# # Causal masking of the layer-1 attention scores moved from TensorE to VectorE, with a new hand-over semaphore

A Trainium2 kernel in raw Bass, reviewed for correctness before it was run.

## The reference

~~~python
import numpy as np
import jax
import jax.numpy as jnp
def _softmax(x, axis=-1):
    return jax.nn.softmax(x, axis=axis)
def _gelu(x):
    return jax.nn.gelu(x, approximate=True)
def _silu(x):
    return jax.nn.silu(x)
def _sigmoid(x):
    return jax.nn.sigmoid(x)
def _layernorm(x, axis=-1, eps=1e-05):
    m = jnp.mean(x, axis=axis, keepdims=True)
    v = jnp.var(x, axis=axis, keepdims=True)
    return (x - m) / jnp.sqrt(v + eps)
def _scatter_add(tgt, idx, src, axis=0):
    return tgt.at[idx].add(src)
def _segment_sum(src, seg, n):
    return jax.ops.segment_sum(src, seg, n)
kernel_name = 'mk_vit_tower_postln_d1_tok_img768_r4_76e0e3'
def setup_inputs(seed: int=0):
    np.random.seed(seed)
    _w = jnp.asarray
    def _rec_inputs():
        import jax
        import jax.numpy as jnp
        _rk = jax.random.key(seed)
        x = -9.25966e-05 + 0.999892 * jax.random.normal(jax.random.fold_in(_rk, 1), (64, 3, 112, 112), jnp.float32)
        return x
    x = _rec_inputs()
    def _L0_tok_setup():
        import jax, jax.numpy as jnp
        import numpy as np
        PATCH = 16
        EMBED = 192
        key = jax.random.key(seed)
        k1, k2 = jax.random.split(key)
        x = jax.random.normal(k1, (64, 3, 128, 96), dtype=jnp.float32)
        W = jax.random.normal(k2, (EMBED, 3 * PATCH * PATCH), dtype=jnp.float32) * (1.0 / np.sqrt(3 * PATCH * PATCH))
        return {'x': x, 'W': W}
    _L0_tok_all = _L0_tok_setup()
    _L0_tok_in = {k: v for k, v in _L0_tok_all.items() if k in ('W',)}
    del _L0_tok_all
    def _L0_attn_setup():
        import jax, jax.numpy as jnp
        import numpy as np
        N_HEAD = 12
        key = jax.random.key(seed)
        ks = jax.random.split(key, 6)
        B, T, C = (8, 256, 192)
        x = jax.random.normal(ks[0], (B, T, C), dtype=jnp.float32)
        w_attn = jax.random.normal(ks[1], (C, 3 * C), dtype=jnp.float32) * 0.02
        b_attn = jnp.zeros((3 * C,), dtype=jnp.float32)
        w_proj = jax.random.normal(ks[2], (C, C), dtype=jnp.float32) * 0.02
        b_proj = jnp.zeros((C,), dtype=jnp.float32)
        rel_emb = jax.random.normal(ks[3], (2 * 256 - 1, C // N_HEAD), dtype=jnp.float32) * 0.02
        return {'x': x, 'w_attn': w_attn, 'b_attn': b_attn, 'w_proj': w_proj, 'b_proj': b_proj, 'rel_emb': rel_emb}
    _L0_attn_all = _L0_attn_setup()
    _L0_attn_in = {k: v for k, v in _L0_attn_all.items() if k in ('w_attn', 'b_attn', 'w_proj', 'b_proj', 'rel_emb')}
    del _L0_attn_all
    def _L0_ffn_setup():
        import jax, jax.numpy as jnp
        import numpy as np
        DIM = 192
        NUM_HEADS = 12
        HEAD_DIM = DIM // NUM_HEADS
        SCALE = HEAD_DIM ** (-0.5)
        NUM_EXPERTS = 8
        RANK = 16
        ALPHA = 32
        TOPK = 2
        SCALING = ALPHA / RANK
        B, S = (8, 256)
        key = jax.random.key(seed)
        ks = jax.random.split(key, 12)
        d, e, r = (DIM, NUM_EXPERTS, RANK)
        inp = {'x': jax.random.normal(ks[0], (B, S, d), jnp.float32), 'Wg': jax.random.normal(ks[1], (e, d), jnp.float32) * 0.02, 'bg': jax.random.normal(ks[2], (e,), jnp.float32) * 0.02, 'Wqkv': jax.random.normal(ks[3], (3 * d, d), jnp.float32) * 0.02, 'bqkv': jax.random.normal(ks[4], (3 * d,), jnp.float32) * 0.02, 'Wproj': jax.random.normal(ks[5], (d, d), jnp.float32) * 0.02, 'bproj': jax.random.normal(ks[6], (d,), jnp.float32) * 0.02, 'A': jax.random.normal(ks[7], (e, r, d), jnp.float32) * 0.05, 'ba': jax.random.normal(ks[8], (e, r), jnp.float32) * 0.02, 'Bm': jax.random.normal(ks[9], (e, 3 * d, r), jnp.float32) * 0.05, 'bb': jax.random.normal(ks[10], (e, 3 * d), jnp.float32) * 0.02}
        return inp
    _L0_ffn_all = _L0_ffn_setup()
    _L0_ffn_in = {k: v for k, v in _L0_ffn_all.items() if k in ('Wg', 'bg', 'Wqkv', 'bqkv', 'Wproj', 'bproj', 'A', 'ba', 'Bm', 'bb')}
    del _L0_ffn_all
    return {'x': x, 'L0_tok_W': _L0_tok_in['W'], 'L0_attn_w_attn': _L0_attn_in['w_attn'], 'L0_attn_b_attn': _L0_attn_in['b_attn'], 'L0_attn_w_proj': _L0_attn_in['w_proj'], 'L0_attn_b_proj': _L0_attn_in['b_proj'], 'L0_attn_rel_emb': _L0_attn_in['rel_emb'], 'L0_ffn_Wg': _L0_ffn_in['Wg'], 'L0_ffn_bg': _L0_ffn_in['bg'], 'L0_ffn_Wqkv': _L0_ffn_in['Wqkv'], 'L0_ffn_bqkv': _L0_ffn_in['bqkv'], 'L0_ffn_Wproj': _L0_ffn_in['Wproj'], 'L0_ffn_bproj': _L0_ffn_in['bproj'], 'L0_ffn_A': _L0_ffn_in['A'], 'L0_ffn_ba': _L0_ffn_in['ba'], 'L0_ffn_Bm': _L0_ffn_in['Bm'], 'L0_ffn_bb': _L0_ffn_in['bb']}
def reference(x, L0_tok_W, L0_attn_w_attn, L0_attn_b_attn, L0_attn_w_proj, L0_attn_b_proj, L0_attn_rel_emb, L0_ffn_Wg, L0_ffn_bg, L0_ffn_Wqkv, L0_ffn_bqkv, L0_ffn_Wproj, L0_ffn_bproj, L0_ffn_A, L0_ffn_ba, L0_ffn_Bm, L0_ffn_bb):
    import jax
    import jax.numpy as jnp
    def _L0_tok_ref(x, W):
        import jax, jax.numpy as jnp
        import numpy as np
        PATCH = 16
        EMBED = 192
        B, C, H, Wd = x.shape
        p = PATCH
        hp, wp = (H // p, Wd // p)
        patches = x.reshape(B, C, hp, p, wp, p).transpose(0, 1, 2, 4, 3, 5)
        patches = patches.reshape(B, C, hp * wp, p, p).transpose(0, 2, 1, 3, 4)
        patches = patches.reshape(B, hp * wp, C * p * p)
        return jnp.einsum('bnd,ed->bne', patches, W)
    def _L0_attn_ref(x, w_attn, b_attn, w_proj, b_proj, rel_emb):
        import jax, jax.numpy as jnp
        import numpy as np
        N_HEAD = 12
        b, t, c = x.shape
        h = N_HEAD
        d = c // h
        scale = d ** (-0.5)
        qkv = x @ w_attn + b_attn
        q, k, v = jnp.split(qkv, 3, axis=-1)
        split_heads = lambda z: z.reshape(b, t, h, d).transpose(0, 2, 1, 3)
        q, k, v = map(split_heads, (q, k, v))
        q = q * scale
        scores = jnp.einsum('bhid,bhjd->bhij', q, k)
        rel = rel_emb[:t]
        rel = jnp.concatenate([jnp.zeros_like(rel[:1]), rel], axis=0)[:-1]
        scores = scores + jnp.einsum('bhid,jd->bhij', q, rel)
        causal = jnp.tril(jnp.ones((t, t), dtype=bool))
        scores = jnp.where(causal, scores, -jnp.inf)
        probs = jax.nn.softmax(scores, axis=-1)
        y = jnp.einsum('bhij,bhjd->bhid', probs, v)
        y = y.transpose(0, 2, 1, 3).reshape(b, t, c)
        return y @ w_proj + b_proj
    def _L0_ffn_ref(x, Wg, bg, Wqkv, bqkv, Wproj, bproj, A, ba, Bm, bb):
        import jax, jax.numpy as jnp
        import numpy as np
        DIM = 192
        NUM_HEADS = 12
        HEAD_DIM = DIM // NUM_HEADS
        SCALE = HEAD_DIM ** (-0.5)
        NUM_EXPERTS = 8
        RANK = 16
        ALPHA = 32
        TOPK = 2
        SCALING = ALPHA / RANK
        B, S = (8, 256)
        b, s, d = x.shape
        t = b * s
        xf = x.reshape(t, d)
        probs = jax.nn.softmax(xf @ Wg.T + bg, axis=-1)
        top_w, top_idx = jax.lax.top_k(probs, TOPK)
        combine = jnp.zeros((t, NUM_EXPERTS), x.dtype).at[jnp.arange(t)[:, None], top_idx].add(top_w)
        h = jnp.einsum('td,erd->ter', xf, A) + ba
        hw = h * combine[:, :, None]
        delta = jnp.einsum('ter,eor->to', hw, Bm) + combine @ bb
        delta = delta * SCALING
        qkv = xf @ Wqkv.T + bqkv + delta
        qkv = qkv.reshape(b, s, 3, NUM_HEADS, HEAD_DIM)
        qkv = jnp.transpose(qkv, (2, 0, 3, 1, 4))
        q, k, v = (qkv[0], qkv[1], qkv[2])
        attn = jax.nn.softmax(jnp.einsum('bhsd,bhtd->bhst', q, k) * SCALE, axis=-1)
        out = jnp.einsum('bhst,bhtd->bhsd', attn, v)
        out = jnp.transpose(out, (0, 2, 1, 3)).reshape(b, s, d)
        return out @ Wproj.T + bproj
    h = _L0_tok_ref(x, L0_tok_W)
    h = _layernorm(h + _L0_attn_ref(h, L0_attn_w_attn, L0_attn_b_attn, L0_attn_w_proj, L0_attn_b_proj, L0_attn_rel_emb), axis=-1)
    h = _layernorm(h + _L0_ffn_ref(h, L0_ffn_Wg, L0_ffn_bg, L0_ffn_Wqkv, L0_ffn_bqkv, L0_ffn_Wproj, L0_ffn_bproj, L0_ffn_A, L0_ffn_ba, L0_ffn_Bm, L0_ffn_bb), axis=-1)
    return h
_drawn_inputs = setup_inputs
def setup_inputs(seed=0):
    import zlib
    import numpy as np
    out = dict(_drawn_inputs(seed))
    spreads = {'L0_attn_b_attn': (0.0, 0.267), 'L0_attn_b_proj': (0.0, 0.1)}
    factors = {'L0_attn_rel_emb': 8.0,
     'L0_ffn_Wg': 8.0,
     'L0_ffn_bg': 8.0,
     'L0_ffn_Wqkv': 3.971,
     'L0_ffn_bqkv': 8.0,
     'L0_ffn_Wproj': 3.498,
     'L0_ffn_bproj': 21.832,
     'L0_ffn_A': 8.0,
     'L0_ffn_ba': 8.0,
     'L0_ffn_Bm': 8.0,
     'L0_ffn_bb': 8.0}
    for name, (base, spread) in spreads.items():
        noise = np.random.default_rng([zlib.crc32(name.encode()), seed]).standard_normal(out[name].shape)
        drawn = base * np.exp(spread * noise) if base else spread * noise
        out[name] = jnp.asarray(drawn.astype(out[name].dtype))
    for name, factor in factors.items():
        out[name] = (out[name] * factor).astype(out[name].dtype)
    return out
~~~

## The kernel before

This version passed the check below.

~~~python
from contextlib import ExitStack
import concourse.bass as bass
from concourse import mybir
F32 = mybir.dt.float32
BF16 = mybir.dt.bfloat16
U32 = mybir.dt.uint32
ALU = mybir.AluOpType
ACT = mybir.ActivationFunctionType
AX = mybir.AxisListType
S = 49
T = 2 * S
TILES = 32
TOK = TILES * T
NB = 128
BLOCKS = (TOK + NB - 1) // NB
E = 192
C = 96
H = 12
KX = 6
NE = 8
R = 16
ER = NE * R
PB = 64
PP = PB + S
HB = 3
HB2 = 8
TAIL = 64 + S + 1
RING = 6 * T
LEAD = 8
XS = 5
OS = 3
VR = 6
VB = 4
SCALE = 0.25
LORA_SCALE = 2.0
EPS = 1e-5
NEG = -1e30
POS = 4 * NB
V0 = 384
def first_token(b):
    return NB * b
def tokens(b):
    return min(NB, TOK - NB * b)
def last_tile(b):
    return (NB * b + tokens(b) - 1) // T
def first_use(b):
    return max(0, -(-(NB * b - T + 1) // T))
def block_of(t):
    return (T * t + T - 1) // NB
CHAINS = [(1, t) for t in range(LEAD)]
for j in range(TILES - LEAD):
    CHAINS += [(2, j), (1, LEAD + j)]
CHAINS += [(2, j) for j in range(TILES - LEAD, TILES)]
SLOT1 = [CHAINS.index((1, t)) for t in range(TILES)]
SLOT2 = [CHAINS.index((2, t)) for t in range(TILES)]
def by_slot(slots):
    return lambda n: [b for b in range(BLOCKS) if slots[b] == n]
START = [SLOT1[first_use(b)] for b in range(BLOCKS)]
DONE1 = [SLOT1[last_tile(b)] + (b == BLOCKS - 1) for b in range(BLOCKS)]
DONE2 = [SLOT2[last_tile(b)] + (b == BLOCKS - 1) for b in range(BLOCKS)]
FIRST = -3
SLOTS = max(DONE2) + 3
WORK = {n: 0.0 for n in range(-9, SLOTS)}
for n in range(len(CHAINS)):
    WORK[n] += 4
    WORK[n + 1] += 7
for b in range(BLOCKS):
    for n, work in ((DONE1[b] + 2, 4), (DONE1[b] + 3, 5), (DONE1[b] + 4, 2), (DONE2[b] + 2, 4)):
        WORK[n] += work
EMBED = [max(FIRST, n - 3) for n in START]
QKV1 = [max(FIRST + 1, n - 2) for n in START]
QKV2 = [max(DONE1[b] + 5, SLOT2[first_use(b)] - 2) for b in range(BLOCKS)]
PRODUCTS = ((EMBED, 13), (QKV1, 14), (QKV2, 19))
for slots, work in PRODUCTS:
    for n in slots:
        WORK[n] += work
def window(slots, b):
    if slots is EMBED:
        first, last = max(FIRST, START[b] - 8, QKV1[b] - 4), max(FIRST, QKV1[b] - 1)
    elif slots is QKV1:
        first, last = max(FIRST + 1, START[b] - 5, EMBED[b] + 1), max(FIRST + 1, START[b] - 2)
    else:
        first, last = DONE1[b] + 5, max(DONE1[b] + 5, SLOT2[first_use(b)] - 2)
    first, last = max([first] + slots[b - 1:b]), min([last] + slots[b + 1:b + 2])
    apart = [n for n in range(first, last + 1) if n not in slots[:b] + slots[b + 1:]]
    return apart or range(first, last + 1)
for _ in range(40):
    for slots, work in PRODUCTS:
        for b in range(BLOCKS):
            open_slots = window(slots, b)
            WORK[slots[b]] -= work
            slots[b] = min(open_slots, key=lambda n: (WORK[n], abs(n - slots[b])))
            WORK[slots[b]] += work
embeds = by_slot(EMBED)
turns = by_slot(QKV1)
out1 = by_slot([n + 2 for n in DONE1])
turns1 = by_slot([n + 3 for n in DONE1])
routers = by_slot([n + 4 for n in DONE1])
qkv2s = by_slot(QKV2)
out2 = by_slot([n + 2 for n in DONE2])
def moves(t):
    found = []
    for s in range(2):
        at = 0
        while at < S:
            b, row = divmod(T * t + S * s + at, NB)
            k = min(NB - row, S - at)
            found.append((b, row, s, at, k))
            at += k
    return found
def moved(t):
    return 32 * sum(len(moves(u)) for u in range(t % VB, t + 1, VB))
def tiles_from(n, slots):
    return [t for t in range(TILES) if slots[block_of(t)] == n]
def attention(n):
    return CHAINS[n] if 0 <= n < len(CHAINS) else (0, 0)
def pieces(b):
    slot, n = first_token(b) % RING, tokens(b)
    head = min(n, RING - slot)
    return [(slot, 0, head)] + ([(0, head, n - head)] if n > head else [])
def build(nc, x, tok_w, w1a_in, w1b_in, pos_in, const_in, p1_in, lora_in, w2_in, b2_in, p2_in, out):
    with ExitStack() as ctx:
        def sb(name, shape, dt=F32):
            return ctx.enter_context(nc.sbuf_tensor(name, shape, dt))
        def sem(name):
            return ctx.enter_context(nc.semaphore(name))
        ps = ctx.enter_context(nc.psum_tensor("ps", [128, 8, 512], F32))
        const = sb("const", [128, 266])
        ident = const[:, 0:128]
        ident2 = const[:, 128:256]
        kmask = const[0:64, 256:258]
        iota8 = const[:, 258:266]
        ident2_bf = sb("ident2_bf", [128, 128], BF16)
        causal = sb("causal", [128, 6 * S], BF16)
        eps_col = sb("eps_col", [128, 1])
        xs = sb("xs", [128, XS, KX, NB])
        tokw = sb("tokw", [128, KX, E])
        w1a = sb("w1a", [128, 3 * E])
        w1b = sb("w1b", [128, 3 * E])
        p1 = sb("p1", [C + 1, 2, E])
        lora = sb("lora", [C + 1, 2, ER + NE])
        w2 = sb("w2", [C + 1 + NE, 2, 3 * E])
        b2 = sb("b2", [ER, 3 * E])
        p2 = sb("p2", [C + 1, 2, E])
        h = sb("h", [128, BLOCKS, E])
        ht0 = sb("ht0", [128, HB, NB])
        tail = sb("tail", [128, TOK])
        yt = sb("yt", [C + 1, 2, TOK])
        h1t = sb("h1t", [C + 1 + NE, 2, HB2, NB])
        hwt = sb("hwt", [ER, HB2, NB])
        class Layer:
            def __init__(self, n):
                self.q = sb(f"q{n}", [64, 3, RING])
                self.k = sb(f"k{n}", [64, 3, RING])
                self.kbd = [sb(f"kbd{n}_{u}", [64, 2, 3, T]) for u in range(2)]
                self.vrow = [sb(f"vrow{n}_{u}", [128, E]) for u in range(VR)]
                self.vbd = [sb(f"vbd{n}_{u}", [PP, 2, E]) for u in range(VB)]
                self.res = [sb(f"res{n}_{u}", [128, E]) for u in range(2)]
                self.st = sb(f"st{n}", [128, 6])
                self.pad = sb(f"pad{n}", [1, 1])
                self.mv = sb(f"mv{n}", [128, BLOCKS, 2])
                self.lnv = sb(f"lnv{n}", [128, BLOCKS])
                self.rstd = sb(f"rstd{n}", [128, BLOCKS])
                self.shift = sb(f"shift{n}", [128, BLOCKS])
                self.qk_done = sem(f"qk_done{n}")
                self.qk_ready = sem(f"qk_ready{n}")
                self.kbd_ready = sem(f"kbd_ready{n}")
                self.v_done = sem(f"v_done{n}")
                self.v_rows = sem(f"v_rows{n}")
                self.v_ready = [sem(f"v_ready{n}_{u}") for u in range(VB)]
                self.proj_done = sem(f"proj_done{n}")
                self.res_ready = sem(f"res_ready{n}")
                self.st_ready = sem(f"st_ready{n}")
                self.mv_ready = sem(f"mv_ready{n}")
                self.lnv_ready = sem(f"lnv_ready{n}")
                self.rstd_ready = sem(f"rstd_ready{n}")
                self.shift_ready = sem(f"shift_ready{n}")
                self.ln_ready = sem(f"ln_ready{n}")
        L1 = Layer(1)
        L2 = Layer(2)
        probs = [sb(f"probs{u}", [PP, H, 64]) for u in range(2)]
        pt = [sb(f"pt{u}", [PP, 6, PP]) for u in range(2)]
        mx = sb("mx", [PP, H])
        psum = sb("psum", [PP, H])
        rsum = sb("rsum", [PP, H])
        o_sb = [sb(f"o{u}", [128, E]) for u in range(OS)]
        nmax = sb("nmax", [128, BLOCKS])
        ex = sb("ex", [128, NE])
        esum = sb("esum", [128, 1])
        resum = sb("resum", [128, 1])
        top8 = sb("top8", [128, 8])
        idx8 = sb("idx8", [128, 8], U32)
        en = sb("en", [128, NE])
        pick0 = sb("pick0", [128, NE])
        pick1 = sb("pick1", [128, NE])
        comb = sb("comb", [128, 1 + NE])
        hw = sb("hw", [128, ER])
        scores_done = sem("scores_done")
        mx_ready = sem("mx_ready")
        sub_ready = sem("sub_ready")
        exp_ready = sem("exp_ready")
        sum_ready = sem("sum_ready")
        rsum_ready = sem("rsum_ready")
        p_ready = sem("p_ready")
        ptr_done = [sem(f"ptr_done{u}") for u in range(2)]
        pt_ready = [sem(f"pt_ready{u}") for u in range(2)]
        pv_done = sem("pv_done")
        yt_ready = sem("yt_ready")
        emb_done = sem("emb_done")
        h_ready = sem("h_ready")
        htr_done = sem("htr_done")
        ht_ready = sem("ht_ready")
        h1tr_done = sem("h1tr_done")
        h1t_ready = sem("h1t_ready")
        route_done = sem("route_done")
        nmax_ready = sem("nmax_ready")
        ex_ready = sem("ex_ready")
        router_step = sem("router_step")
        hw_ready = sem("hw_ready")
        hwtr_done = sem("hwtr_done")
        hwt_ready = sem("hwt_ready")
        x0_loaded = [sem(f"x0_loaded{u}") for u in range(3)]
        tokw_loaded = [sem(f"tokw_loaded{u}") for u in range(3)]
        x_loaded = [sem(f"x_loaded{u}") for u in range(XS)]
        const_loaded = sem("const_loaded")
        w1a_loaded = sem("w1a_loaded")
        w1b_loaded = sem("w1b_loaded")
        pos_loaded = [sem(f"pos_loaded{u}") for u in range(2)]
        p1_loaded = sem("p1_loaded")
        lora_loaded = sem("lora_loaded")
        w2_loaded = sem("w2_loaded")
        b2_loaded = sem("b2_loaded")
        p2_loaded = sem("p2_loaded")
        out_stored = [sem(f"out_stored{u}") for u in range(OS)]
        pool_step = sem("pool_step")
        masks_ready = sem("masks_ready")
        ones_ready = sem("ones_ready")
        zeros_ready = sem("zeros_ready")
        block = ctx.enter_context(nc.Block())
        @block.sync
        def _(sp):
            def load_x(b):
                sp.dma_start(xs[:, b % XS], x[b]).then_inc(x_loaded[b % XS], 16)
            for u in range(3):
                sp.dma_start(xs[:, 0, 2 * u:2 * u + 2], x[0, :, 2 * u:2 * u + 2]).then_inc(x0_loaded[u], 16)
            load_x(1)
            sp.dma_start(w1a[:], w1a_in).then_inc(w1a_loaded, 16)
            sp.dma_start(w1b[:], w1b_in).then_inc(w1b_loaded, 16)
            sp.dma_start(tail[64:128, 0:POS], pos_in[:, 0:POS]).then_inc(pos_loaded[0], 16)
            load_x(2)
            load_x(3)
            sp.dma_start(p1[:], p1_in).then_inc(p1_loaded, 16)
            sp.dma_start(tail[64:128, POS:TOK], pos_in[:, POS:TOK]).then_inc(pos_loaded[1], 16)
            sp.dma_start(lora[:], lora_in).then_inc(lora_loaded, 16)
            load_x(4)
            sp.dma_start(w2[:], w2_in).then_inc(w2_loaded, 16)
            sp.dma_start(b2[:], b2_in).then_inc(b2_loaded, 16)
            sp.dma_start(p2[:], p2_in).then_inc(p2_loaded, 16)
            def place_values(L, t, slot_of):
                sp.wait_ge(L.v_rows, block_of(t) + 1)
                if t >= VB:
                    sp.wait_ge(pv_done, slot_of[t - VB] + 1)
                for b, row, s, at, k in moves(t):
                    for e in range(2):
                        sp.dma_start(L.vbd[t % VB][e * PB + at:e * PB + at + k, s].rearrange("p (u e c) -> p u e c", u=3, e=2)[:, :, e],
                                     L.vrow[b % VR][row:row + k, e * C:(e + 1) * C].rearrange("p (u c) -> p u c", u=3)).then_inc(L.v_ready[t % VB], 16)
            sp.wait_ge(zeros_ready, 2)
            for n in range(FIRST, SLOTS):
                for b in embeds(n):
                    if b + XS < BLOCKS:
                        sp.wait_ge(emb_done, b + 1)
                        load_x(b + XS)
                for t in tiles_from(n - 1, QKV1):
                    place_values(L1, t, SLOT1)
                for t in tiles_from(n - 1, QKV2):
                    place_values(L2, t, SLOT2)
                for b in out2(n):
                    k = tokens(b)
                    sp.wait_ge(L2.ln_ready, b + 1)
                    sp.dma_start(out[first_token(b):first_token(b) + k], o_sb[b % OS][0:k]
                                 ).then_inc(out_stored[b % OS], 16)
            for u in range(OS):
                sp.wait_ge(out_stored[u], 16 * len(range(u, BLOCKS, OS)))
        @block.gpsimd
        def _(pool):
            nc.gpsimd.memset(causal[:], 0.0).then_inc(pool_step, 1)
            pool.wait_ge(pool_step, 1)
            cz = causal[:].rearrange("p (h j) -> p h j", h=6)
            for p0 in (0, PB):
                nc.gpsimd.affine_select(out=cz[p0:p0 + 64], in_=cz[p0:p0 + 64], compare_op=ALU.is_ge, fill=NEG,
                                        base=0, pattern=[[0, 6], [-1, S]], channel_multiplier=1
                                        ).then_inc(pool_step, 1)
            pool.wait_ge(pool_step, 3)
            nc.gpsimd.memset(eps_col[:], EPS)
            pool.wait_ge(const_loaded, 16)
            nc.gpsimd.tensor_copy(ident2_bf[:], ident2).then_inc(masks_ready, 1)
            def block_diagonal(n):
                layer, t = attention(n)
                if not layer:
                    return
                L, slot_of = (L1, SLOT1) if layer == 1 else (L2, SLOT2)
                pool.wait_ge(L.qk_ready, block_of(t) + 1)
                if t >= 2:
                    pool.wait_ge(scores_done, slot_of[t - 2] + 1)
                at = T * t % RING
                for e in range(2):
                    last = nc.gpsimd.tensor_scalar(L.kbd[t % 2][:, e], L.k[:, :, at:at + T], kmask[:, e:e + 1], 1.0,
                                                   ALU.mult, ALU.mult)
                last.then_inc(L.kbd_ready, 1)
            def normalise(L, b, to):
                k = tokens(b)
                pool.wait_ge(L.rstd_ready, b + 1)
                nc.gpsimd.tensor_scalar(L.shift[0:k, b:b + 1], L.mv[0:k, b, 0:1], L.rstd[0:k, b:b + 1], -1.0,
                                        ALU.mult, ALU.mult).then_inc(L.shift_ready, 1)
                pool.wait_ge(L.shift_ready, b + 1)
                nc.gpsimd.tensor_scalar(to, L.res[b % 2][0:k], L.rstd[0:k, b:b + 1], L.shift[0:k, b:b + 1],
                                        ALU.mult, ALU.add).then_inc(L.ln_ready, 1)
            block_diagonal(0)
            block_diagonal(1)
            for n in range(SLOTS):
                for b in out1(n):
                    normalise(L1, b, h[0:tokens(b), b, :])
                for b in out2(n):
                    if b >= OS:
                        pool.wait_ge(out_stored[b % OS], 16 * (b // OS))
                    normalise(L2, b, o_sb[b % OS][0:tokens(b)])
                block_diagonal(n + 2)
        @block.tensor
        def _(pe):
            def embed(b, free):
                k = tokens(b)
                if free:
                    pe.wait_ge(*free)
                if b > 0:
                    pe.wait_ge(x_loaded[b % XS], 16 * ((b - 1) // XS + 1 if b % XS == 0 else b // XS + 1))
                for m in range(KX):
                    if b == 0 and m % 2 == 0:
                        pe.wait_ge(x0_loaded[m // 2], 16)
                        pe.wait_ge(tokw_loaded[m // 2], 16)
                    last = nc.tensor.matmul(ps[0:k, 5, 0:E], xs[:, b % XS, m, 0:k], tokw[:, m, :],
                                            start=(m == 0), stop=(m == KX - 1))
                last.then_inc(emb_done, 1)
                return h_ready, b + 1
            def transpose_h(b, free):
                k = tokens(b)
                if free:
                    pe.wait_ge(*free)
                pe.wait_ge(h_ready, b + 1)
                if b == 0:
                    pe.wait_ge(const_loaded, 16)
                nc.tensor.transpose(ps[:, 6, 0:k], h[0:k, b, 0:128], ident[0:k, 0:k])
                nc.tensor.transpose(ps[0:64, 6, 128:128 + k], h[0:k, b, 128:E], ident[0:k, 0:k]
                                    ).then_inc(htr_done, 1)
                return ht_ready, b + 1
            def project_qk1(b, free):
                k, lo = tokens(b), first_token(b)
                if free:
                    pe.wait_ge(*free)
                for m in range(3):
                    nc.tensor.matmul(ps[:, 4, m * NB:m * NB + k], w1a[:, m * 128:(m + 1) * 128],
                                     ht0[:, b % HB, 0:k], start=True, stop=False)
                    last = nc.tensor.matmul(ps[:, 4, m * NB:m * NB + k], w1b[0:TAIL, m * 128:(m + 1) * 128],
                                            tail[0:TAIL, lo:lo + k], start=False, stop=True)
                last.then_inc(L1.qk_done, 1)
                return L1.qk_ready, b + 1
            def project_qk2(b, free):
                k, lo = tokens(b), first_token(b)
                if free:
                    pe.wait_ge(*free)
                for m in range(3):
                    cols = slice(m * 128, (m + 1) * 128)
                    nc.tensor.matmul(ps[:, 4, m * NB:m * NB + k], w2[0:C, 1, cols], h1t[0:C, 1, b % HB2, 0:k],
                                     start=True, stop=False)
                    nc.tensor.matmul(ps[:, 4, m * NB:m * NB + k], w2[:, 0, cols], h1t[:, 0, b % HB2, 0:k],
                                     start=False, stop=False)
                    last = nc.tensor.matmul(ps[:, 4, m * NB:m * NB + k], b2[:, cols], hwt[:, b % HB2, 0:k],
                                            start=False, stop=True)
                last.then_inc(L2.qk_done, 1)
                return L2.qk_ready, b + 1
            def scores(L, t, n):
                if n > 0:
                    pe.wait_ge(sub_ready, n)
                else:
                    pe.wait_ge(masks_ready, 1)
                if L is L1:
                    for half in range(2):
                        rows = slice(64 * half, 64 * half + 64)
                        nc.tensor.matmul(ps[:, half, 0:6 * S], ident2_bf[rows], causal[rows], start=True, stop=False)
                pe.wait_ge(L.kbd_ready, t + 1)
                at = T * t % RING
                for m in range(3):
                    for half in range(2):
                        for s in range(2):
                            last = nc.tensor.matmul(
                                ps[s * PB:s * PB + S, half, m * T:(m + 1) * T],
                                L.q[32 * half:32 * half + 32, m, at + s * S:at + (s + 1) * S],
                                L.kbd[t % 2][32 * half:32 * half + 32, :, m, s * S:(s + 1) * S],
                                start=(L is L2), stop=(L is L2 or m == 2))
                last.then_inc(scores_done, 1)
            def project_v(L, b, parts, free):
                k = tokens(b)
                if free:
                    pe.wait_ge(*free)
                for m, (src, w) in enumerate(parts):
                    last = nc.tensor.matmul(ps[0:k, 6, 0:E], src[:, 0:k], w[:, V0:V0 + E],
                                            start=(m == 0), stop=(m == len(parts) - 1))
                last.then_inc(L.v_done, 1)
                return L.v_rows, b + 1
            def transpose_probs(n):
                pf = probs[n % 2][:].rearrange("p h j -> p (h j)")
                if n > 0:
                    pe.wait_ge(yt_ready, n)
                pe.wait_ge(p_ready, n + 1)
                for half in range(2):
                    for g in range(3):
                        k = (3 * half + g) * 128
                        last = nc.tensor.transpose(ps[0:PP, 2 + half, g * PP:(g + 1) * PP], pf[:, k:k + PP],
                                                   ident[0:PP, 0:PP])
                    last.then_inc(ptr_done[half], 1)
            def weigh_values(L, t, n):
                pe.wait_ge(L.v_ready[t % VB], moved(t))
                values = L.vbd[t % VB][:].rearrange("p s (u c g) -> p s u c g", u=3, g=2)
                for half in range(2):
                    pe.wait_ge(pt_ready[half], n + 1)
                    for s in range(2):
                        for g in range(3):
                            last = nc.tensor.matmul(
                                ps[32 * g:32 * g + 32, 2, half * T + s * S:half * T + (s + 1) * S],
                                values[:, s, (3 * half + g) // 2, :, (3 * half + g) % 2],
                                pt[n % 2][:, 3 * half + g, s * PB:s * PB + S], start=True, stop=True)
                last.then_inc(pv_done, 1)
            def out_project(L, w, b, slot_of, free):
                k, lo = tokens(b), first_token(b)
                if free:
                    pe.wait_ge(*free)
                pe.wait_ge(yt_ready, slot_of[last_tile(b)] + 1)
                nc.tensor.matmul(ps[0:k, 5, 0:E], yt[0:C, 1, lo:lo + k], w[0:C, 1, :], start=True, stop=False)
                nc.tensor.matmul(ps[0:k, 5, 0:E], yt[:, 0, lo:lo + k], w[:, 0, :], start=False, stop=True
                                 ).then_inc(L.proj_done, 1)
                return L.res_ready, b + 1
            def transpose_h1(b, free):
                k = tokens(b)
                if free:
                    pe.wait_ge(*free)
                pe.wait_ge(L1.ln_ready, b + 1)
                for c in range(2):
                    last = nc.tensor.transpose(ps[0:C, 4, c * NB:c * NB + k], h[0:k, b, c * C:(c + 1) * C],
                                               ident[0:k, 0:k])
                last.then_inc(h1tr_done, 1)
                return h1t_ready, b + 1
            def route(b):
                k, lo = tokens(b), first_token(b)
                if b > 0:
                    pe.wait_ge(hwt_ready, b)
                pe.wait_ge(h1t_ready, b + 1)
                nc.tensor.matmul(ps[0:k, 7, 0:ER + NE], h1t[0:C, 1, b % HB2, 0:k], lora[0:C, 1, :],
                                 start=True, stop=False)
                nc.tensor.matmul(ps[0:k, 7, 0:ER + NE], h1t[0:C + 1, 0, b % HB2, 0:k], lora[:, 0, :],
                                 start=False, stop=True).then_inc(route_done, 1)
            def transpose_hw(b):
                k = tokens(b)
                pe.wait_ge(hw_ready, b + 1)
                nc.tensor.transpose(ps[0:1 + NE, 7, 128:128 + k], comb[0:k], ident[0:k, 0:k])
                nc.tensor.transpose(ps[0:ER, 7, 0:k], hw[0:k], ident[0:k, 0:k]).then_inc(hwtr_done, 1)
            def values1(b):
                lo = first_token(b)
                return [(ht0[:, b % HB], w1a[:]), (tail[0:TAIL, lo:lo + tokens(b)], w1b[0:TAIL])]
            def values2(b):
                return [(h1t[0:C, 1, b % HB2], w2[0:C, 1, :]), (h1t[:, 0, b % HB2], w2[:, 0, :]),
                        (hwt[:, b % HB2], b2[:])]
            bank4 = None
            bank5 = None
            bank6 = None
            for n in range(FIRST, SLOTS):
                layer, t = attention(n)
                before, u = attention(n - 1)
                if layer == 1:
                    scores(L1, t, n)
                if layer == 2:
                    scores(L2, t, n)
                for b in out1(n):
                    if b == 0:
                        pe.wait_ge(p1_loaded, 16)
                        pe.wait_ge(ones_ready, 1)
                    bank5 = out_project(L1, p1, b, SLOT1, bank5)
                for b in out2(n):
                    if b == 0:
                        pe.wait_ge(p2_loaded, 16)
                    bank5 = out_project(L2, p2, b, SLOT2, bank5)
                for b in turns(n):
                    bank6 = transpose_h(b, bank6)
                if before:
                    if n == 1:
                        pe.wait_ge(zeros_ready, 2)
                    transpose_probs(n - 1)
                for b in turns1(n):
                    bank4 = transpose_h1(b, bank4)
                for b in qkv2s(n):
                    pe.wait_ge(hwt_ready, b + 1)
                    if b == 0:
                        pe.wait_ge(w2_loaded, 16)
                        pe.wait_ge(b2_loaded, 16)
                    bank6 = project_v(L2, b, values2(b), bank6)
                    bank4 = project_qk2(b, bank4)
                for b in turns(n):
                    pe.wait_ge(ht_ready, b + 1)
                    if b == 0:
                        pe.wait_ge(w1a_loaded, 16)
                        pe.wait_ge(w1b_loaded, 16)
                        pe.wait_ge(pos_loaded[0], 16)
                    if first_token(b) + tokens(b) > POS >= first_token(b):
                        pe.wait_ge(pos_loaded[1], 16)
                    bank6 = project_v(L1, b, values1(b), bank6)
                    bank4 = project_qk1(b, bank4)
                for b in embeds(n):
                    bank5 = embed(b, bank5)
                if before == 1:
                    weigh_values(L1, u, n - 1)
                if before == 2:
                    weigh_values(L2, u, n - 1)
                for b in routers(n):
                    transpose_hw(b)
                for b in turns1(n):
                    if b == 0:
                        pe.wait_ge(lora_loaded, 16)
                    route(b)
        @block.scalar
        def _(act):
            nc.scalar.preload_act_table_set("natural_log_exp_and_others")
            for u in range(3):
                act.dma_start(tokw[:, 2 * u:2 * u + 2], tok_w[:, 2 * u:2 * u + 2]).then_inc(tokw_loaded[u], 16)
            act.dma_start(const[:], const_in).then_inc(const_loaded, 16)
            def take_h(b):
                k = tokens(b)
                act.wait_ge(emb_done, b + 1)
                nc.scalar.copy(h[0:k, b, :], ps[0:k, 5, 0:E]).then_inc(h_ready, 1)
            def take_ht(b):
                k, lo = tokens(b), first_token(b)
                act.wait_ge(htr_done, b + 1)
                if b >= HB:
                    act.wait_ge(L1.qk_done, b - HB + 1)
                nc.scalar.copy(ht0[:, b % HB, 0:k], ps[:, 6, 0:k])
                nc.scalar.copy(tail[0:64, lo:lo + k], ps[0:64, 6, 128:128 + k]).then_inc(ht_ready, 1)
            def take_qk(L, b, slot_of):
                act.wait_ge(L.qk_done, b + 1)
                gone = last_tile(b) - RING // T
                if gone >= 0:
                    act.wait_ge(scores_done, slot_of[gone] + 1)
                src = ps[:, 4, 0:3 * NB].rearrange("p (m n) -> p m n", m=3)
                for slot, at, k in pieces(b):
                    nc.scalar.copy(L.k[:, :, slot:slot + k], src[64:128, :, at:at + k])
                for slot, at, k in pieces(b):
                    last = nc.scalar.activation(L.q[:, :, slot:slot + k], src[0:64, :, at:at + k], ACT.Copy,
                                                scale=SCALE)
                last.then_inc(L.qk_ready, 1)
            def exponent(n):
                act.wait_ge(sub_ready, n + 1)
                p = probs[n % 2][:, :, 0:S]
                nc.scalar.activation(p, p, ACT.Exp).then_inc(exp_ready, 1)
            def take_v(L, b, slot_of):
                k = tokens(b)
                act.wait_ge(L.v_done, b + 1)
                if b >= VR:
                    act.wait_ge(pv_done, slot_of[last_tile(b - VR)] + 1)
                nc.scalar.copy(L.vrow[b % VR][0:k], ps[0:k, 6, 0:E]).then_inc(L.v_rows, 1)
            def take_pt(n):
                if n >= 2:
                    act.wait_ge(pv_done, n - 1)
                for half in range(2):
                    act.wait_ge(ptr_done[half], n + 1)
                    nc.scalar.copy(pt[n % 2][:, 3 * half:3 * half + 3, :].rearrange("p g i -> p (g i)"),
                                   ps[0:PP, 2 + half, 0:3 * PP]).then_inc(pt_ready[half], 1)
            def take_y(n, t):
                act.wait_ge(pv_done, n + 1)
                nc.scalar.copy(yt[0:C, :, T * t:T * t + T],
                               ps[0:C, 2, 0:2 * T].rearrange("p (c t) -> p c t", c=2)).then_inc(yt_ready, 1)
            def take_h1(b):
                k, lo = tokens(b), first_token(b)
                act.wait_ge(h1tr_done, b + 1)
                if b >= HB2:
                    act.wait_ge(L2.qk_done, b - HB2 + 1)
                nc.scalar.copy(h1t[0:C, :, b % HB2, 0:k],
                               ps[0:C, 4, 0:2 * NB].rearrange("p (c t) -> p c t", c=2)[:, :, 0:k]
                               ).then_inc(h1t_ready, 1)
            def router_exp(b):
                k = tokens(b)
                act.wait_ge(nmax_ready, b + 1)
                nc.scalar.activation(ex[0:k], ps[0:k, 7, ER:ER + NE], ACT.Exp, bias=nmax[0:k, b:b + 1],
                                     accum_out=esum[0:k, 0:1]).then_inc(ex_ready, 1)
            def take_hw(b):
                k, lo = tokens(b), first_token(b)
                act.wait_ge(hwtr_done, b + 1)
                nc.scalar.copy(h1t[C:C + 1 + NE, 0, b % HB2, 0:k], ps[0:1 + NE, 7, 128:128 + k])
                nc.scalar.copy(hwt[:, b % HB2, 0:k], ps[0:ER, 7, 0:k]).then_inc(hwt_ready, 1)
            def inverse_deviation(L, b):
                k = tokens(b)
                act.wait_ge(L.mv_ready, b + 1)
                nc.scalar.activation(L.lnv[0:k, b:b + 1], L.mv[0:k, b, 1:2], ACT.Ln, bias=eps_col[0:k, 0:1]
                                     ).then_inc(L.lnv_ready, 1)
                act.wait_ge(L.lnv_ready, b + 1)
                nc.scalar.activation(L.rstd[0:k, b:b + 1], L.lnv[0:k, b:b + 1], ACT.Exp, scale=-0.5
                                     ).then_inc(L.rstd_ready, 1)
            for n in range(FIRST, SLOTS):
                layer, t = attention(n)
                before, u = attention(n - 1)
                for b in routers(n):
                    router_exp(b)
                for b in turns(n):
                    take_ht(b)
                if before:
                    take_pt(n - 1)
                for b in turns1(n):
                    take_h1(b)
                if n == 0:
                    act.wait_ge(masks_ready, 1)
                if layer:
                    exponent(n)
                for b in qkv2s(n):
                    take_v(L2, b, SLOT2)
                    take_qk(L2, b, SLOT2)
                for b in out1(n):
                    inverse_deviation(L1, b)
                for b in out2(n):
                    inverse_deviation(L2, b)
                for b in turns(n):
                    take_v(L1, b, SLOT1)
                    take_qk(L1, b, SLOT1)
                for b in embeds(n):
                    take_h(b)
                if before:
                    take_y(n - 1, u)
                for b in routers(n):
                    take_hw(b)
        @block.vector
        def _(dve):
            nc.vector.memset(probs[0][:], 0.0)
            for u in range(VB):
                last = nc.vector.memset(L1.vbd[u][:], 0.0)
            last.then_inc(zeros_ready, 1)
            nc.vector.memset(probs[1][:], 0.0)
            nc.vector.memset(comb[:], 1.0)
            for u in range(VB):
                last = nc.vector.memset(L2.vbd[u][:], 0.0)
            last.then_inc(zeros_ready, 1)
            nc.vector.memset(yt[C:C + 1, 0, :], 1.0)
            nc.vector.memset(h1t[C:C + 1 + NE, 0], 1.0).then_inc(ones_ready, 1)
            dve.wait_ge(zeros_ready, 2)
            dve.wait_ge(const_loaded, 16)
            score_view = ps[0:PP, 0:2, 0:6 * S].rearrange("p b (h j) -> p b h j", j=S)
            def probs_view(n):
                return probs[n % 2][:].rearrange("p (b h) j -> p b h j", b=2)[:, :, :, 0:S]
            def spread(a):
                return a[:].rearrange("p (b h) -> p b h", b=2)[:, :, :, None].to_broadcast([PP, 2, 6, S])
            def largest(n):
                dve.wait_ge(scores_done, n + 1)
                nc.vector.tensor_reduce(mx[:].rearrange("p (b h) -> p b h", b=2), score_view, AX.X, ALU.max
                                        ).then_inc(mx_ready, 1)
            def subtract(n):
                dve.wait_ge(mx_ready, n + 1)
                if n >= 2:
                    dve.wait_ge(ptr_done[1], n - 1)
                nc.vector.tensor_tensor(probs_view(n), score_view, spread(mx), ALU.subtract
                                        ).then_inc(sub_ready, 1)
            def sum_probs(n):
                dve.wait_ge(exp_ready, n + 1)
                nc.vector.tensor_reduce(psum[:].rearrange("p (b h) -> p b h", b=2), probs_view(n), AX.X, ALU.add
                                        ).then_inc(sum_ready, 1)
            def invert_sums(n):
                dve.wait_ge(sum_ready, n + 1)
                nc.vector.reciprocal(rsum[:], psum[:]).then_inc(rsum_ready, 1)
            def scale_probs(n):
                dve.wait_ge(rsum_ready, n + 1)
                nc.vector.tensor_tensor(probs_view(n), probs_view(n), spread(rsum), ALU.mult).then_inc(p_ready, 1)
            def add_residual(L, b):
                k = tokens(b)
                dve.wait_ge(L.proj_done, b + 1)
                if b >= 2:
                    dve.wait_ge(L.ln_ready, b - 1)
                nc.vector.tensor_tensor(L.res[b % 2][0:k], ps[0:k, 5, 0:E], h[0:k, b, :], ALU.add
                                        ).then_inc(L.res_ready, 1)
            def ln_stats(L, b):
                k = tokens(b)
                dve.wait_ge(L.res_ready, b + 1)
                nc.vector.bn_stats(L.st[0:k], L.res[b % 2][0:k]).then_inc(L.st_ready, 1)
            def ln_aggregate(L, b):
                k = tokens(b)
                dve.wait_ge(L.st_ready, b + 1)
                nc.vector.memset(L.pad[:], 0.0)
                nc.vector.bn_aggr(L.mv[0:k, b, :], L.st[0:k]).then_inc(L.mv_ready, 1)
            def router_max(b):
                k = tokens(b)
                dve.wait_ge(route_done, b + 1)
                nc.vector.tensor_reduce(nmax[0:k, b:b + 1], ps[0:k, 7, ER:ER + NE], AX.X, ALU.max,
                                        negate=True).then_inc(nmax_ready, 1)
            def combine(b):
                k = tokens(b)
                if b > 0:
                    dve.wait_ge(hwtr_done, b)
                dve.wait_ge(ex_ready, b + 1)
                nc.vector.reciprocal(resum[0:k], esum[0:k])
                nc.vector.max(top8[0:k], ex[0:k]).then_inc(router_step, 1)
                dve.wait_ge(router_step, 4 * b + 1)
                nc.vector.tensor_scalar(en[0:k], ex[0:k], resum[0:k, 0:1], LORA_SCALE, ALU.mult, ALU.mult)
                nc.vector.max_index(idx8[0:k], top8[0:k], ex[0:k]).then_inc(router_step, 1)
                dve.wait_ge(router_step, 4 * b + 2)
                nc.vector.scalar_tensor_tensor(out=pick0[0:k], in0=iota8[0:k], scalar=idx8[0:k, 0:1], in1=en[0:k],
                                               op0=ALU.is_equal, op1=ALU.mult)
                nc.vector.scalar_tensor_tensor(out=pick1[0:k], in0=iota8[0:k], scalar=idx8[0:k, 1:2], in1=en[0:k],
                                               op0=ALU.is_equal, op1=ALU.mult).then_inc(router_step, 1)
                dve.wait_ge(router_step, 4 * b + 3)
                nc.vector.tensor_tensor(comb[0:k, 1:1 + NE], pick0[0:k], pick1[0:k], ALU.add).then_inc(router_step, 1)
                dve.wait_ge(router_step, 4 * b + 4)
                nc.vector.tensor_tensor(
                    hw[0:k].rearrange("p (e r) -> p e r", e=NE),
                    ps[0:k, 7, 0:ER].rearrange("p (e r) -> p e r", e=NE),
                    comb[0:k, 1:1 + NE][:, :, None].to_broadcast([k, NE, R]), ALU.mult).then_inc(hw_ready, 1)
            for n in range(SLOTS):
                layer, t = attention(n)
                for b in routers(n):
                    router_max(b)
                if layer:
                    largest(n)
                    subtract(n)
                for b in out1(n):
                    add_residual(L1, b)
                for b in out2(n):
                    add_residual(L2, b)
                for b in out1(n):
                    ln_stats(L1, b)
                for b in out2(n):
                    ln_stats(L2, b)
                for b in routers(n):
                    combine(b)
                for b in out1(n):
                    ln_aggregate(L1, b)
                for b in out2(n):
                    ln_aggregate(L2, b)
                if layer:
                    sum_probs(n)
                    invert_sums(n)
                    scale_probs(n)
_INS = ['x', 'L0_tok_W', 'L0_attn_w_attn', 'L0_attn_b_attn', 'L0_attn_w_proj', 'L0_attn_b_proj', 'L0_attn_rel_emb',
        'L0_ffn_Wg', 'L0_ffn_bg', 'L0_ffn_Wqkv', 'L0_ffn_bqkv', 'L0_ffn_Wproj', 'L0_ffn_bproj', 'L0_ffn_A',
        'L0_ffn_ba', 'L0_ffn_Bm', 'L0_ffn_bb']
_OUT = ((64, 49, 192), 'float32')
def kernel(**inputs):
    import numpy as _np
    import concourse.bacc as _bacc
    from concourse import mybir as _mybir
    from concourse.bass_utils import run_bass_kernel_spmd as _run
    a = {name: _np.asarray(inputs[name]) for name in _INS}
    def zeros(*shape):
        return _np.zeros(shape, _np.float32)
    x = a['x'].reshape(64, 3, 7, 16, 7, 16).transpose(1, 3, 5, 0, 2, 4).reshape(KX, 128, TOK)
    px = zeros(KX, 128, BLOCKS * NB)
    px[:, :, :TOK] = x
    px = px.reshape(KX, 128, BLOCKS, NB).transpose(2, 1, 0, 3)
    tokw = a['L0_tok_W'].T.reshape(KX, 128, E).transpose(1, 0, 2)
    qk = [[(6 * r + 2 * m + e) * 16 + d for r in range(2) for e in range(2) for d in range(16)] for m in range(3)]
    order = [part * E + col for m in range(3) for part in range(2) for col in qk[m]]
    order += [2 * E + (4 * u + 2 * g + e) * 16 + d for e in range(2) for u in range(3) for d in range(16) for g in range(2)]
    is_k = [part for m in range(3) for part in range(2) for _ in range(64)]
    order = _np.array(order)
    k_cols = _np.flatnonzero(_np.array(is_k) == 1)
    wa = a['L0_attn_w_attn'][:, order]
    w1a = wa[0:128]
    w1b = zeros(128, 3 * E)
    w1b[0:64] = wa[128:E]
    w1b[65:64 + S, k_cols] = _np.tile(a['L0_attn_rel_emb'][0:S - 1], (1, len(k_cols) // 16))
    w1b[64 + S] = a['L0_attn_b_attn'][order]
    pos = zeros(64, TOK)
    pos[0:S] = _np.tile(_np.eye(S, dtype=_np.float32), (1, TOK // S))
    pos[S] = 1.0
    const = zeros(128, 266)
    const[:, 0:128] = _np.eye(128, dtype=_np.float32)
    const[:, 128:256] = _np.tile(_np.eye(64, dtype=_np.float32), (2, 2))
    for p in range(64):
        const[p, 256 + p // 16 % 2] = 1.0
    const[:, 258:266] = _np.arange(NE, dtype=_np.float32)
    p1 = zeros(C + 1, 2, E)
    p1[0:C] = a['L0_attn_w_proj'].reshape(2, C, E).transpose(1, 0, 2)
    p1[C, 0] = a['L0_attn_b_proj']
    p2 = zeros(C + 1, 2, E)
    p2[0:C] = a['L0_ffn_Wproj'].T.reshape(2, C, E).transpose(1, 0, 2)
    p2[C, 0] = a['L0_ffn_bproj']
    lora = zeros(C + 1, 2, ER + NE)
    lora[0:C, :, 0:ER] = a['L0_ffn_A'].reshape(ER, E).T.reshape(2, C, ER).transpose(1, 0, 2)
    lora[0:C, :, ER:] = a['L0_ffn_Wg'].T.reshape(2, C, NE).transpose(1, 0, 2)
    lora[C, 0, 0:ER] = a['L0_ffn_ba'].reshape(ER)
    lora[C, 0, ER:] = a['L0_ffn_bg']
    w2 = zeros(C + 1 + NE, 2, 3 * E)
    w2[0:C] = a['L0_ffn_Wqkv'].T[:, order].reshape(2, C, 3 * E).transpose(1, 0, 2)
    w2[C, 0] = a['L0_ffn_bqkv'][order]
    w2[C + 1:, 0] = a['L0_ffn_bb'][:, order]
    b2 = a['L0_ffn_Bm'].transpose(0, 2, 1).reshape(ER, 3 * E)[:, order]
    nc = _bacc.Bacc("TRN2", target_bir_lowering=False, num_devices=1)
    arrays, args = {}, []
    for name, laid in (('x', px), ('tokw', tokw), ('w1a', w1a), ('w1b', w1b), ('pos', pos), ('const', const),
                       ('p1', p1), ('lora', lora), ('w2', w2), ('b2', b2), ('p2', p2)):
        laid = _np.ascontiguousarray(laid, dtype=_np.float32)
        arrays[f"in_{name}"] = laid
        args.append(nc.dram_tensor(f"in_{name}", laid.shape, _mybir.dt.from_np(laid.dtype),
                                   kind="ExternalInput").ap())
    args.append(nc.dram_tensor("out_0", (TOK, E), _mybir.dt.from_np(_np.dtype(_OUT[1])), kind="ExternalOutput").ap())
    build(nc, *args)
    r = _run(nc, [arrays], core_ids=[0])
    return r.results[0]["out_0"].reshape(_OUT[0])
~~~

## The change

The causal mask of layer 1 was put into PSUM by two identity matmuls per tile, and the score matmuls accumulated on top. This version drops those matmuls. VectorE adds the bf16 `causal` tile while it copies the scores from PSUM into `probs`, then takes the row maximum and subtracts it in SBUF. The score banks can therefore be released as soon as the masked copy is done, through the new semaphore `masked`, and TensorE can start the next tile's scores earlier.

~~~diff
--- before.py
+++ after.py
@@ -195,8 +195,9 @@
         pick1 = sb("pick1", [128, NE])
         comb = sb("comb", [128, 1 + NE])
         hw = sb("hw", [128, ER])
         scores_done = sem("scores_done")
+        masked = sem("masked")
         mx_ready = sem("mx_ready")
         sub_ready = sem("sub_ready")
         exp_ready = sem("exp_ready")
         sum_ready = sem("sum_ready")
@@ -377,16 +378,12 @@
                                             start=False, stop=True)
                 last.then_inc(L2.qk_done, 1)
                 return L2.qk_ready, b + 1
             def scores(L, t, n):
-                if n > 0:
+                if n > 0 and CHAINS[n - 1][0] == 1:
+                    pe.wait_ge(masked, CHAINS[n - 1][1] + 1)
+                elif n > 0:
                     pe.wait_ge(sub_ready, n)
-                else:
-                    pe.wait_ge(masks_ready, 1)
-                if L is L1:
-                    for half in range(2):
-                        rows = slice(64 * half, 64 * half + 64)
-                        nc.tensor.matmul(ps[:, half, 0:6 * S], ident2_bf[rows], causal[rows], start=True, stop=False)
                 pe.wait_ge(L.kbd_ready, t + 1)
                 at = T * t % RING
                 for m in range(3):
                     for half in range(2):
@@ -394,9 +391,9 @@
                             last = nc.tensor.matmul(
                                 ps[s * PB:s * PB + S, half, m * T:(m + 1) * T],
                                 L.q[32 * half:32 * half + 32, m, at + s * S:at + (s + 1) * S],
                                 L.kbd[t % 2][32 * half:32 * half + 32, :, m, s * S:(s + 1) * S],
-                                start=(L is L2), stop=(L is L2 or m == 2))
+                                start=True, stop=True)
                 last.then_inc(scores_done, 1)
             def project_v(L, b, parts, free):
                 k = tokens(b)
                 if free:
@@ -650,18 +647,28 @@
             def probs_view(n):
                 return probs[n % 2][:].rearrange("p (b h) j -> p b h j", b=2)[:, :, :, 0:S]
             def spread(a):
                 return a[:].rearrange("p (b h) -> p b h", b=2)[:, :, :, None].to_broadcast([PP, 2, 6, S])
-            def largest(n):
+            mask_view = causal[0:PP].rearrange("p (h j) -> p h j", h=6)[:, None].to_broadcast([PP, 2, 6, S])
+            def mask_scores(n):
                 dve.wait_ge(scores_done, n + 1)
-                nc.vector.tensor_reduce(mx[:].rearrange("p (b h) -> p b h", b=2), score_view, AX.X, ALU.max
-                                        ).then_inc(mx_ready, 1)
-            def subtract(n):
-                dve.wait_ge(mx_ready, n + 1)
+                if n == 0:
+                    dve.wait_ge(masks_ready, 1)
                 if n >= 2:
                     dve.wait_ge(ptr_done[1], n - 1)
-                nc.vector.tensor_tensor(probs_view(n), score_view, spread(mx), ALU.subtract
-                                        ).then_inc(sub_ready, 1)
+                nc.vector.tensor_tensor(probs_view(n), score_view, mask_view, ALU.add).then_inc(masked, 1)
+            def largest(n, scores):
+                if CHAINS[n][0] == 1:
+                    dve.wait_ge(masked, CHAINS[n][1] + 1)
+                else:
+                    dve.wait_ge(scores_done, n + 1)
+                    if n >= 2:
+                        dve.wait_ge(ptr_done[1], n - 1)
+                nc.vector.tensor_reduce(mx[:].rearrange("p (b h) -> p b h", b=2), scores, AX.X, ALU.max
+                                        ).then_inc(mx_ready, 1)
+            def subtract(n, scores):
+                dve.wait_ge(mx_ready, n + 1)
+                nc.vector.tensor_tensor(probs_view(n), scores, spread(mx), ALU.subtract).then_inc(sub_ready, 1)
             def sum_probs(n):
                 dve.wait_ge(exp_ready, n + 1)
                 nc.vector.tensor_reduce(psum[:].rearrange("p (b h) -> p b h", b=2), probs_view(n), AX.X, ALU.add
                                         ).then_inc(sum_ready, 1)
@@ -718,10 +725,15 @@
                 layer, t = attention(n)
                 for b in routers(n):
                     router_max(b)
                 if layer:
-                    largest(n)
-                    subtract(n)
+                    if layer == 1:
+                        mask_scores(n)
+                        largest(n, probs_view(n))
+                        subtract(n, probs_view(n))
+                    else:
+                        largest(n, score_view)
+                        subtract(n, score_view)
                 for b in out1(n):
                     add_residual(L1, b)
                 for b in out2(n):
                     add_residual(L2, b)
~~~

## The check

The check is the build for the chip, then a run in the instruction-level simulator with its race detector on. The run must end, and the outputs must be finite and agree with the reference within bounds. The ways it can end:

A. it passes
B. a data race: two accesses to the same memory (SBUF, PSUM or DRAM) that nothing orders, a PSUM bank conflict among them
C. a semaphore race: a wait that different increments can meet, or an increment or clear that is not ordered with a wait and can change what the wait sees
D. deadlock or hang: instructions wait on each other for ever, whether the build finds the cycle, the simulator stops, or the run times out
E. NaN or inf turns up in an output or on the way
F. wrong values: finite, but they differ from the reference by more than the check allows
G. a read of memory that was never written or still holds another tile's data, or an access out of bounds
H. the build refuses the kernel: no space, an operand or instruction that the hardware rules do not allow, or a check of the builder such as low-precision accumulation
I. the chip stops the program with an error

## The review, before the run

**Score banks 0 and 1, coverage.** This is the first risk.

- The score matmuls write `ps[s * PB:s * PB + S, half, ...]`. With `PB` = 64 and `S` = 49 those are partitions 0..48 and 64..112.
- The reader is `score_view = ps[0:PP, 0:2, 0:6 * S]` with `PP` = 113, so it also takes partitions 49..63.
- In the old version the removed matmul wrote `ps[:, half, 0:6 * S]` on all 128 partitions. It put `causal` rows 49..63, which are all zero, into that gap.
- Layer-2 slots did not rewrite the gap. They came after eight layer-1 slots, so they read those zeros.
- Every other user of `ps` stays in banks 2 to 7: transposes and PV in 2 and 3, QK and h1 in 4, embed and projection in 5, h and V in 6, router in 7. No `memset` touches `ps`.

After the change nothing ever writes partitions 49..63 of banks 0 and 1. The Trainium skill's PSUM page says that a matmul leaves the data of a quadrant's inactive partitions untouched, so M = 49 does not fill them.

`mask_scores(0)` then reads 15 partitions × 588 never-written words, which are NaN in the simulator. The NaN goes to `probs[0]` rows 49..63 and then through max, subtract, exp, sum and scale.

`weigh_values` picks only columns `s * PB:s * PB + S` of `pt`, so a pure data-movement transpose would keep the NaN out of the output. A transpose computed as a product with `ident` would spread it to every column, because NaN × 0 is NaN. Either way the read itself is of unwritten memory, in the first slot. The rest of the kernel avoids such reads: `probs`, `vbd`, `comb`, `yt` and `h1t` have their gaps set by memset.

**Release of the score banks.** This is safe. After a layer-1 slot, PE waits `masked` ≥ `CHAINS[n - 1][1] + 1`. Layer-1 tiles run in order 0..31 with one increment each, so tile t gives t + 1. Later layer-1 work reads `probs_view(n)`, not PSUM. After a layer-2 slot, PE still waits `sub_ready` ≥ n, with one increment per slot.

**`probs` reuse.** This is safe. The first writer of slot n is now `mask_scores`, and it carries the `ptr_done[1]` ≥ n − 1 wait. The layer-2 path has the same wait in `largest`. Within a slot, `masked` orders the masked write before the reduce, `mx_ready` orders the reduce before the in-place subtract, and `sub_ready` orders the subtract before ACT's exp.

**`mx` reuse.** The old PE wait on `sub_ready` no longer orders `subtract(n - 1)` before `largest(n)` after layer-1 slots. `sum_probs(n - 1)` waits `exp_ready`, which follows `sub_ready`, so the order still holds.

**Mask readiness.** This is safe. DVE waits `masks_ready` at n = 0, and `CHAINS[0]` is layer 1. Pool raises it after waiting `pool_step` ≥ 3, so both selects are done. PE no longer reads `causal` or `ident2_bf`.

**Accumulation flags.** `start=True, stop=True` on disjoint columns is what layer 2 already did. Nothing accumulates.

**Shapes and build rules.** `mask_view` has free steps 0, 49, 1, which is three free dimensions like `spread`. The add has one PSUM and one SBUF input, and its output is fp32 in SBUF. No buffer is added, and one more semaphore fits.

**Numerics.** Score plus −1e30 gives an exp of 0. The diagonal is always open, so used rows have a finite maximum.

**Deadlock.** `mask_scores(n)` needs `scores(n)` and the transposes of slot n − 2. `scores(n)` needs slot n − 1's masked copy or subtract. There is no cycle.

**Least trusted place:** `nc.vector.tensor_tensor(probs_view(n), score_view, mask_view, ALU.add)` on partitions 49..63. The doubt left is whether it is reported as an unwritten read or as a NaN.

Chances: A 8, B 3, C 1, D 1, E 34, F 2, G 48, H 2, I 1.

Forecast: G

## The result

The version read memory that it had not written, or went out of bounds.

~~~text
RuntimeError: Attempt to read data for psum tensor ps (id: 1) accessed memory that's partially uninitialized
~~~

## The repair

A later version passed the same check. Against the failing version:

~~~diff
--- before.py
+++ after.py
@@ -383,6 +383,12 @@
                     pe.wait_ge(masked, CHAINS[n - 1][1] + 1)
                 elif n > 0:
                     pe.wait_ge(sub_ready, n)
+                else:
+                    pe.wait_ge(masks_ready, 1)
+                if n == 0:
+                    for half in range(2):
+                        rows = slice(64 * half, 64 * half + 64)
+                        nc.tensor.matmul(ps[:, half, 0:6 * S], ident2_bf[rows], causal[rows], start=True, stop=True)
                 pe.wait_ge(L.kbd_ready, t + 1)
                 at = T * t % RING
                 for m in range(3):
~~~

## Why

**The fault.** `score_view = ps[0:PP, 0:2, 0:6 * S]` reads partitions 0..112 of banks 0 and 1, because `PP = PB + S` is 64 + 49 = 113. The score matmuls write `ps[s * PB:s * PB + S, half, m * T:(m + 1) * T]`. For s = 0 and 1 that is partitions 0..48 and 64..112. In the free dimension the three values of m cover 3 × 98 = 294 = `6 * S` columns, so there is no hole in the columns. In the partitions there is one: 49..63, 15 partitions × 2 banks × 294 words.

Before the change, layer-1 slots issued `nc.tensor.matmul(ps[:, half, 0:6 * S], ident2_bf[rows], causal[rows], start=True, stop=False)`. Its purpose was the mask, but it also wrote all 128 partitions. The `causal` rows that land in the gap, 49..63 for bank 0 and 113..127 for bank 1, are zero, since `is_ge` keeps every column j ≤ 48 there. The gap therefore held zeros, for layer-1 slots and for the layer-2 slots that come after them. The change removed this matmul, and no other instruction writes that gap. The remaining users of `ps` stay in banks 2 to 7.

**How the message comes about.** `CHAINS[0]` is `(1, 0)`, so slot 0 is layer 1. PE issues the twelve score matmuls and raises `scores_done`. VectorE passes its waits and runs `nc.vector.tensor_tensor(probs_view(n), score_view, mask_view, ALU.add)`. That operand mixes 98 written partitions with 15 unwritten ones, which fits "psum tensor ps" and "partially uninitialized". Ordering is not at issue: no wait could make the gap written.

**The repair.** Under `if n == 0:` the repair issues the same full-height matmul once per bank, with `start=True, stop=True`. The score matmuls follow on the same engine and overwrite 0..48 and 64..112, also with `start=True`. The identity product is not accumulated, and tile 0 is not masked twice. Of what the product wrote, partitions 49..63 and 113..127 remain, all zero, and `score_view` reads the first of the two. Nothing rewrites them later, so one write serves every slot of both layers.

The branch `else: pe.wait_ge(masks_ready, 1)` is needed because PE again reads `ident2_bf` and `causal`, which Pool builds. It does nothing for the gap. The `masked` waits in the diff's context are unchanged.

This cures the read: every word of `score_view` now has a defined value. The gap rows become harmless finite rows, and `weigh_values` skips them by taking `s * PB:s * PB + S` of `pt`. Reading the two 49-partition halves separately would also avoid the gap, at more VectorE instructions (not run).

**Not settled.** The message names the tensor but neither the instruction nor the partitions. The location rests on the arithmetic and on the repair, which adds writes only to these two banks. Since the run stopped at the read, it does not show whether the junk rows would have reached the output through the transposes.

## On a chip

The read itself would run on a chip: by the Trainium skill's PSUM page, PSUM reads 0.0 for the first kernel of a fresh process and otherwise holds what the previous kernel left. By the code, finite leftovers stay in rows that `weigh_values` skips, so they should do no harm. An inf or NaN left there could spoil real rows only if the transpose really multiplies by `ident`, which no run shows.

## The review in hindsight

The review forecast G, and the cause it named agrees with the message and the repair. The deciding step was to compare the partitions written with the partitions read, and then to ask what the deleted matmul had written besides the mask: "It put `causal` rows 49..63, which are all zero, into that gap." It then went through the other users of `ps` bank by bank before saying that nothing else fills the hole.

It left a large share, 34, on E, with the stated doubt "whether it is reported as an unwritten read or as a NaN". The run stopped at a read of partly unwritten `ps`, so the NaN's path through max, exp and the transpose was not reached. Its checks of `masked`, of `probs` reuse and of `mx` are consistent with the repair, which passed with those lines unchanged.

## What to carry to other kernels

When a change deletes a write that looked like pure arithmetic, list every partition and column that it wrote, and check that each later read of that region still has a writer ordered before it. A full-height matmul or seed can initialise padding rows that narrower matmuls skip. On trn2 a matmul leaves the data of inactive partitions in its quadrants untouched, so two blocks of 49 rows at partitions 0 and 64 leave 49..63 unwritten. Waits that are all correct do not help against such a hole.
